# A change to a kernel

A Trainium2 kernel in raw Bass. Each change is traced through the code before it is run; then its result is given, and at the end why.

## The inputs

From the reference program:

~~~python
kernel_name = 'mk_hybrid_d2_jaxref_r8_94bdb5'
~~~

The reference program's inputs, by name, type and shape:

~~~text
L0_attn_a_x: float32 [16, 512, 128]
L0_attn_a_WQ: float32 [128, 128]
L0_attn_a_bQ: float32 [128]
L0_attn_a_WK: float32 [128, 128]
L0_attn_a_bK: float32 [128]
L0_attn_a_WV: float32 [128, 128]
L0_attn_a_bV: float32 [128]
L0_attn_a_WO: float32 [128, 128]
L0_attn_a_bO: float32 [128]
L0_attn_a_rel_pos_table: float32 [511, 16]
L0_attn_b_in_proj_w: float32 [512, 128]
L0_attn_b_conv_w: float32 [256, 4]
L0_attn_b_conv_b: float32 [256]
L0_attn_b_x_proj_w: float32 [40, 256]
L0_attn_b_dt_proj_w: float32 [256, 8]
L0_attn_b_dt_proj_b: float32 [256]
L0_attn_b_A_log: float32 [256, 16]
L0_attn_b_Dp: float32 [256]
L0_attn_b_out_proj_w: float32 [128, 256]
L0_ffn_wf: float32 [128, 128]
L0_ffn_uf: float32 [128, 128]
L0_ffn_bf: float32 [128]
L0_ffn_wi: float32 [128, 128]
L0_ffn_ui: float32 [128, 128]
L0_ffn_bi: float32 [128]
L0_ffn_wc: float32 [128, 128]
L0_ffn_uc: float32 [128, 128]
L0_ffn_bc: float32 [128]
L0_ffn_wo: float32 [128, 128]
L0_ffn_uo: float32 [128, 128]
L0_ffn_bo: float32 [128]
L0_ffn_in_c: float32 [128]
L1_attn_a_Wq: float32 [128, 128]
L1_attn_a_bq: float32 [128]
L1_attn_a_Wl: float32 [128, 32]
L1_attn_a_bl: float32 [32]
L1_attn_a_Wk: float32 [32, 128]
L1_attn_a_bk: float32 [128]
L1_attn_a_Wv: float32 [32, 128]
L1_attn_a_bv: float32 [128]
L1_attn_a_Wo: float32 [128, 128]
L1_attn_a_bo: float32 [128]
L1_attn_b_Wq: float32 [128, 128]
L1_attn_b_Wk: float32 [128, 128]
L1_attn_b_Wv: float32 [128, 128]
L1_attn_b_Wo: float32 [128, 128]
L1_ffn_router_w: float32 [8, 128]
L1_ffn_expert_w1: float32 [8, 512, 128]
L1_ffn_expert_w2: float32 [8, 128, 512]
~~~

## The kernel

This version passes the check below. Parts that the changes do not touch are left out, as marked.

~~~python
import itertools
from contextlib import ExitStack
import concourse.bass as bass
from concourse import mybir
F32 = mybir.dt.float32
BF16 = mybir.dt.bfloat16
I32 = mybir.dt.int32
ds = bass.ds
ALU = mybir.AluOpType
ACT = mybir.ActivationFunctionType
X = mybir.AxisListType.X
P = 128
NB = 16
T = 512
NTOK = NB * T
HEADS, DK = 16, 8
# ... lines 17 to 38 left out
    def sem(self, name):
        self.sems.append(self.nc.alloc_semaphore(self.prefix + name))
        return self.sems[-1]
# ... lines 42 to 204 left out
def layer_norm(core, x, xn, w):
    AHEAD = 2
# ... lines 207 to 229 left out
def recurrent_ffn(core, x, xn, w, bias):
    H = T // 2
    G = 3
    with core.phase() as ph:
# ... lines 234 to 291 left out
        def _(dve):
# ... lines 293 to 298 left out
            with dve.Fori(0, NB) as t:
                for h in range(2):
# ... lines 301 to 303 left out
                    dve.tensor_tensor(kept[:, h], gate[:, h * G], ch, ALU.mult).then_inc(partial, 1)
# ... lines 305 to 308 left out
                    dve.tensor_tensor(ch, kept[:, h], added[:, h], ALU.add).then_inc(c_ready, 1)
# ... lines 310 to 312 left out
            with dve.Fori(0, NB // 2) as i:
                for u in range(2):
                    dve.wait_ge(wo_ready, 2 * i + u + 1)
                    dve.wait_ge(h_ready, 2 * i + u + 1)
                    dve.tensor_tensor(pre[:, u], from_c[:, :], out_ps[:, u], ALU.add).then_inc(pre_ready, 1)
# ... lines 318 to 329 left out
R = 256
# ... lines 331 to 343 left out
class Routing:
# ... lines 345 to 355 left out
        self.rows = ph.sb("rows", [P, RING_ROWS, TOPK, QT, ROW])
# ... lines 357 to 365 left out
        self.best, self.slot = ph.sb("best", [P, TOPK, QT]), ph.sb("slot", [P, TOPK, QT])
# ... lines 367 to 423 left out
        both = [P, TOPK, QT, E]
# ... lines 425 to 434 left out
    def scale_logits(self, eng, m):
        eng.wait_ge(self.rstd_ready, m + 1)
        eng.tensor_tensor(self.logits[:, :, :], self.raw[:, :, P:WIDE],
                          self.rstd[:, :].unsqueeze(2).to_broadcast([P, QT, E]), ALU.mult).then_inc(self.logits_ready, 1)
    def scale_rows(self, eng, m):
# ... lines 440 to 443 left out
        for r in range(TOPK):
            eng.tensor_tensor(self.rows[:, u, r, :, 0:P], self.raw[:, :, 0:P], by, ALU.mult).then_inc(self.raw_read, 1)
        eng.tensor_copy(self.rows[:, u, :, :, P + 1].bitcast(I32), self.tables["home"][:, :, QT * m:QT * m + QT]
                        ).then_inc(self.rows_ready, 1)
    def parts(self, eng, m):
# ... lines 449 to 451 left out
        eng.tensor_scalar(self.part_log[:, 0], self.norm_log[:, :], -1.0, None, ALU.mult).then_inc(self.parts_ready, 1)
    def locate(self, eng, then, m):
# ... lines 454 to 460 left out
        both = [P, TOPK, QT, E]
# ... lines 462 to 464 left out
        eng.tensor_copy(self.index[:, u], self.slot[:, :, :]).then_inc(self.located, 1)
        eng.wait_ge(self.part_ready, m + 1)
        eng.wait_ge(self.rows_ready, m + 1)
        eng.tensor_copy(self.rows[:, u, :, :, P], self.part[:, :, :]).then_inc(self.marked, 1)
    def scatter(self, pool, m, at, to):
# ... lines 470 to 474 left out
        for k in range(at, to):
            r, t = k // QT, k % QT
            pool.indirect_dma_start(self.rows_dram, bass.IndirectOffsetOnAxis(self.index[:, u, r, t:t + 1], 0),
                                    self.rows[:, u, r, t, :], None).then_inc(self.sent[u], 16)
# ... lines 479 to 510 left out
        then(dve.tensor_tensor_scan(out=upto[:, :], data0=self.tables["ones"][:, 0:E], data1=number[:, :], initial=0.0,
                                    op0=ALU.mult, op1=ALU.add))
# ... lines 513 to 530 left out
def run_tiles(core, rows_dram, back_dram, w_dram, ident, plan):
    RAW, WB, YB = 8, 4, 3
    with core.phase() as ph:
# ... lines 534 to 616 left out
        def _(act):
# ... lines 618 to 622 left out
            def bend(j):
                for k in range(BANKS):
                    act.wait_ge(hid_mm, BANKS * j + k + 1)
                    if k == 0 and j >= 2:
                        act.wait_ge(out_mm, j - 1)
                    act.activation(hidden[:, j % 2, k * HB:(k + 1) * HB].rearrange("p f r -> p (f r)"),
                                   hid_ps[:, j % HB, k], ACT.Gelu).then_inc(gelu, 1)
# ... lines 630 to 638 left out
        def _(dve):
            def weigh(j):
# ... lines 641 to 643 left out
                dve.tensor_tensor(y[:, j % YB], out_ps[:, j % 2, 0:R].rearrange("p (c d) -> p c d", c=C),
                                  raw[:, j % RAW, :, P:P + 1].to_broadcast([P, C, P]), ALU.mult).then_inc(weighed, 1)
# ... lines 646 to 659 left out
    S = 2
    with core.phase() as ph:
        back = ph.sb("back", [P, D, 4, TOPK, P])
        pair = ph.sb("pair", [P, S, 4, P])
# ... lines 664 to 705 left out
PLACES = len(Q_PARTS)
ROWS = PLACES * DK
SHIFT_ROWS = 2
MASKED = -1e30
LOWEST = -3e38
def project(core, x, stacks, v_dram, w, first_loads=None):
    latent, rotary = "wl" in w, "cos" in w
    C = 32 if latent else P
    PB, XB = 3, 4
    SIDES = 2 if rotary else 1
    VB = 1 if rotary else 2
    with core.phase() as ph:
        xn = ph.sb("xn", [P, XB, T])
# ... lines 719 to 743 left out
        def _(pe):
            def sides(n):
                pe.wait_ge(norm.normed, n + 1)
                if latent:
                    if n >= 1:
                        pe.wait_ge(lat_read, n)
                    pe.matmul(lat_ps[0:C, :], w["wl"], xn[:, n % XB], start=True, stop=True).then_inc(lat_mm, 1)
# ... lines 751 to 823 left out
        def _(dve):
            def rotated(n, s):
# ... lines 826 to 828 left out
                dve.tensor_tensor(by_cos[:, s], w["cos"], side_ps[:, s, 0], ALU.mult).then_inc(side_read, 1)
                dve.tensor_tensor(by_sin[:, s], w["sin"], side_ps[:, s, 1], ALU.mult).then_inc(side_read, 1)
# ... lines 831 to 836 left out
            def v_of(n):
                buffer_stored(dve, n)
                dve.wait_ge(v_mm, n + 1)
                dve.tensor_tensor(v_sb[:, n % PB].rearrange("p c d -> p (c d)"), w["bv"], v_ps[:, n % VB], ALU.add
# ... lines 841 to 863 left out
        def _(pool):
            def whole_of(n):
                for s in range(2):
# ... lines 867 to 869 left out
                    pool.tensor_tensor(whole[:, s, n % 2], by_cos[:, s], by_sin[:, s], ALU.add
# ... lines 871 to 882 left out
        def _(sp):
            def store(n, u):
                for first, count in STEPS:
                    for s in range(2):
                        dst = stacks[s][n, :, first:first + count]
# ... lines 888 to 890 left out
                sp.dma_start(v_dram[n].rearrange("p c g d -> p (c g d)"), v_sb[:, u].rearrange("p c d -> p (c d)")
# ... lines 892 to 901 left out
def attend(core, x, stacks, v_dram, shift_dram, w, scale, causal, bias=None, routed=None):
    AHEAD = 2
    if causal:
# ... lines 905 to 909 left out
        misc_at = dict(MT=1, OT=3, WO=5, BT=5, RA=5, RB=5)
    else:
# ... lines 912 to 914 left out
        misc_at = dict(MT=1, OT=3, WO=6, BT=7, RA=6, RB=6)
    NTILE = len(tiles)
    tile_width = [sum(width for _, width, _, _ in tile) for tile in tiles]
    tile_at = [sum(tile_width[:i]) for i in range(NTILE)]
    place = {c: tile_at[i] + at for i, tile in enumerate(tiles) for at, _, c, _ in tile}
    RING = 3
    USES_OF_GROUP = 4 * NTILE
    UNROLL = 1 if USES_OF_GROUP % RING == 0 else RING
    FROM, TO = (3 if routed else UNROLL), NB - 1
    GROUPS = 4 * NB
    HALF = P // 2
    BY_DVE, BY_POOL, LATE = set(), set(), None
    EXP_ORDER = list(itertools.product(range(2), range(NTILE)))
# ... lines 928 to 933 stand in the diff
    def dve_no(group, pair, i, r):
        return 2 * len(BY_DVE) * group + 2 * sorted(BY_DVE).index((pair, i)) + r + 1
    def pool_no(group, pair, i, r):
        return 2 * len(BY_POOL) * group + 2 * sorted(BY_POOL).index((pair, i)) + r + 1
    TURNS = [(0, 1)] if causal else [(0,), (1,)]
    def bank(v, g, pair, i, r):
        return (USES_OF_GROUP * (4 * v + g) + 2 * NTILE * pair + 2 * i + r) % RING
    with core.phase() as ph:
        s_q, s_k = ph.sb("s_q", [P, 2, 2, T], BF16), ph.sb("s_k", [P, 2, 2, T], BF16)
        t_q, t_k = ph.sb("t_q", [P, 2, 2, T], BF16), ph.sb("t_k", [P, 2, 2, T], BF16)
        v_raw, v_st = ph.sb("v_raw", [P, 2, 4, 4, DK]), ph.sb("v_st", [P, 2, 4, 4, 32])
        probs = ph.sb("probs", [P, 2, 4, sum(tile_width)])
        row_max = ph.sb("row_max", [P, 2, 2, 2, 4])
        shift = ph.sb("shift", [16, 2, SHIFT_ROWS, P], BF16)
        o_sb = ph.sb("o_sb", [P, T])
        inv = ph.sb("inv", [P, 4, 2 * 4])
        o_n = ph.sb("o_n", [P, 4, HEADS, DK])
# ... lines 951 to 956 stand in the diff
        s_loaded = [ph.sem(f"s_loaded{u}") for u in range(2)]
        t_loaded = [ph.sem(f"t_loaded{u}") for u in range(2)]
        v_loaded = [ph.sem(f"v_loaded{u}") for u in range(2)]
        m_stored = [ph.sem(f"m_stored{u}") for u in range(2)]
        s_mm = ph.sem("s_mm")
        s_read = ph.sem("s_read")
# ... lines 963 to 995 left out
        def exists(b, k):
            return not isinstance(b, int) or 4 * b + k < GROUPS
# ... lines 998 to 1000 left out
        def _(sp):
            def heads_of(src, bb, g, r):
                return src[ds(bb, 1), 4 * DK * g:4 * DK * (g + 1)
                           ].rearrange("a (q r d) i t -> r (a d i) q t", q=2, r=2)[r]
            def load_s(b, k):
                bb, g = spread(b, k)
                for dst, src in ((s_q, stacks[0]), (s_k, stacks[1])):
                    for r in range(2):
                        sp.dma_start(dst[HALF * r:HALF * r + ROWS, g % 2], heads_of(src, bb, g, r)
                                     ).then_inc(s_loaded[g % 2], 16)
            def load_t(no, b, k):
                bb, g = spread(b, k)
                for dst, src in ((t_q, stacks[0]), (t_k, stacks[1])):
                    for r in range(2):
                        sp.dma_start(dst[HALF * r:HALF * r + ROWS, g % 2], heads_of(src, bb, g, r)
                                     ).then_inc(t_loaded[g % 2], 16)
                store_m(no, b, k)
                sp.wait_ge(m_stored[g % 2], 16 * (2 * bb + g // 2) + 16)
                for r in range(2):
                    at = HALF * r + ROWS
                    sp.dma_start(t_q[at:at + SHIFT_ROWS, g % 2].rearrange("r q (c t) -> r (q c) t", c=4),
                                 shift_dram[ds(bb, 1), 4 * g + 2 * r:4 * g + 2 * r + 2
                                            ].rearrange("a q c r t -> (a r) (q c) t")).then_inc(t_loaded[g % 2], 16)
                if not (isinstance(bb, int) and 4 * bb + g < 2):
                    sp.wait_ge(v_ready, 4 * bb + g + 1)
                sp.dma_start(v_raw[:, g % 2].rearrange("p c j d -> p c (j d)"),
                             v_dram[ds(bb, 1), :, :, g].rearrange("a p c d -> (a p) c d")
                             ).then_inc(v_loaded[g % 2], 16)
            def store_m(no, b, k):
                bb, g = spread(b, k)
                sp.wait_ge(misc_read, no + 1)
                sp.dma_start(shift_dram[ds(bb, 1), 4 * g:4 * g + 4].rearrange("a h c r t -> (a h c) r t"),
                             shift[:, g % 2]).then_inc(m_stored[g % 2], 16)
            load_s(0, 0)
            load_s(0, 1)
            sp.wait_ge(s_mm, USES_OF_GROUP)
            load_s(0, 2)
            sp.wait_ge(zeroed, 3)
            load_t(PREPARED, 0, 0)
            def step(b, g):
                n = 4 * b + g
                if exists(b, g + 3):
                    sp.wait_ge(s_mm, USES_OF_GROUP * (n + 1) + USES_OF_GROUP)
                    load_s(b, g + 3)
                if exists(b, g + 1):
                    if not (isinstance(b, int) and n == 0):
                        sp.wait_ge(t_mm, USES_OF_GROUP * n)
# ... lines 1048 to 1060 left out
            if rt:
                rt.fill_tails(sp)
            for u in range(2):
                sp.wait_ge(s_loaded[u], 64 * (GROUPS // 2))
                sp.wait_ge(t_loaded[u], 96 * (GROUPS // 2))
                sp.wait_ge(v_loaded[u], 16 * (GROUPS // 2))
                sp.wait_ge(m_stored[u], 16 * (GROUPS // 2))
        @block.gpsimd
        def _(pool):
            pool.memset(t_k[:, :, :, :], 1.0).then_inc(zeroed, 1)
            pool.memset(v_st[:, :, :, :, :], 0.0).then_inc(zeroed, 1)
            pool.wait_ge(zeroed, 2)
            for two in range(2):
                at = 2 * DK * two + DK
                pool.memset(v_st[:, two, :, :, at:at + 1], 1.0).then_inc(zeroed, 1)
            pool.wait_ge(zeroed, 4)
            pool.sem_inc(v_ready, 2)
            def values(b, g):
                n = 4 * b + g
                pool.wait_ge(v_loaded[g % 2], 16 * (2 * b + g // 2) + 16)
# ... lines 1081 to 1086 stand in the diff
                    j = 2 * pair + r
                    pool.wait_ge(t_copied, pool_no(4 * b + g, pair, i, r))
                    tile = probs[:, g % 2, j, tile_at[i]:tile_at[i] + width]
                    pool.tensor_tensor(tile, tile, bias["t_whole"][:, 4 * g + j, first - c * P:first - c * P + width],
                                       ALU.add).then_inc(t_biased, 1)
            if not rt:
# ... lines 1093 to 1099 left out
            def then(ins):
                no[0] += 1
                ins.then_inc(rt.pool_step, 1)
                pool.wait_ge(rt.pool_step, no[0])
            def stage_x(m, added, read):
                pool.wait_ge(misc_read, added + 1)
# ... lines 1106 to 1127 stand in the diff
                    rt.parts(pool, b - 2)
            rt.locate(pool, then, NB - 3)
            rt.scatter(pool, NB - 3, 0, 8)
            rt.scatter(pool, NB - 2, 0, 8)
            rt.scatter(pool, NB - 1, 0, 8)
            for u in range(RING_ROWS):
                pool.wait_ge(rt.sent[u], 16 * TOPK * QT * (NB // RING_ROWS))
        @block.tensor
        def _(pe):
            pe.sem_inc(pv_mm, 2)
            pe.wait_ge(zeroed, 4)
            def scores_s(b, v, k, pair, i, r):
                bb, g = spread(b, k)
                if pair == 0 and i == 0 and r == 0:
                    pe.wait_ge(s_loaded[g % 2], 64 * (2 * bb + g // 2) + 64)
# ... lines 1143 to 1148 stand in the diff
                mm.then_inc(s_mm, 1)
            def t_bank_free(b, g, pair, i, r):
                back = 2 * NTILE * pair + 2 * i + r - RING
                group = 4 * b + g
                if back < 0:
                    if isinstance(group, int) and group == 0:
                        return
                    back, group = back + USES_OF_GROUP, group - 1
                pair_was, i_was, r_was = back // (2 * NTILE), back % (2 * NTILE) // 2, back % 2
                if (pair_was, i_was) in BY_DVE:
                    pe.wait_ge(biased, dve_no(group, pair_was, i_was, r_was))
                elif (pair_was, i_was) in BY_POOL:
                    pe.wait_ge(t_copied, pool_no(group, pair_was, i_was, r_was))
                else:
                    pe.wait_ge(expd, exp_no(group, pair_was, i_was, r_was))
            def scores_t(b, v, g, pair, i, heads):
                if pair == 0 and i == 0 and 0 in heads:
                    pe.wait_ge(t_loaded[g % 2], 96 * (2 * b + g // 2) + 96)
                banks = [bank(v, g, pair, i, r) for r in range(2)]
                for r in heads:
                    t_bank_free(b, g, pair, i, r)
                for piece, (at, width, c, first) in enumerate(tiles[i]):
                    last = piece == len(tiles[i]) - 1
                    masked = causal and bias is None and first == c * P
                    parts = 3 if bias is not None and (pair, i) not in BY_DVE | BY_POOL else 0
                    out = [t_ps[:, banks[r], at:at + width] for r in range(2)]
                    for r in heads:
                        rows = slice(HALF * r, HALF * r + ROWS + SHIFT_ROWS)
                        mm = pe.matmul(out[r], t_k[rows, g % 2, pair, c * P:(c + 1) * P],
                                       t_q[rows, g % 2, pair, first:first + width],
# ... lines 1179 to 1181 left out
                    for q in range(parts):
                        for k in range(2):
                            for r in heads:
                                rows = slice(HALF * r, HALF * r + HALF)
                                done = q == 2 and k == 1
                                mm = pe.matmul(out[r], bias["flip"][rows, k],
                                               bias["t"][q][rows, k, 2 * g + pair, first - c * P:first - c * P + width],
# ... lines 1189 to 1191 left out
                    for k in range(2 if masked else 0):
                        for r in heads:
                            rows = slice(HALF * r, HALF * r + HALF)
                            mm = pe.matmul(out[r][:, 0:P], w["ident16"][rows, k], w["mask_t"][rows, k],
# ... lines 1196 to 1198 left out
            def pv(b, k, c, at, to):
                n, g = 4 * b + k, k % 4
                if bias is None and causal and c < 3:
                    pe.wait_ge(expd, exp_no(n, 1, c, 1))
                if not causal and c == 0:
                    pe.wait_ge(expd, USES_OF_GROUP * (n + 1))
                if bias is not None and c < 2:
                    pe.wait_ge(expd, min(max(exp_no(n, pair, c, 1) for pair in range(2)), USES_OF_GROUP * GROUPS + 2))
# ... lines 1207 to 1212 left out
                first = c * P if causal else 0
# ... lines 1214 to 1222 left out
            def mt(no, b, k):
                bb, g = spread(b, k)
                if not (isinstance(no, int) and no == 0):
                    use(no)
                pe.wait_ge(s_read, RING + USES_OF_GROUP * (4 * bb + g) + USES_OF_GROUP)
# ... lines 1228 to 1240 left out
            def wo(no):
                use(no)
                pe.matmul(misc[:, :], w["wo"], o_cat[:, :], start=True, stop=True).then_inc(misc_mm, 1)
# ... lines 1244 to 1256 left out
            def step(b, v, g):
                started = 4 * b + g if isinstance(b, int) else 99
                for pair, i in itertools.product(range(2), range(NTILE)):
# ... lines 1260 to 1267 left out
                    if at == misc_at["MT"] and exists(b, g + 1):
# ... lines 1269 to 1271 left out
                    if at == misc_at["WO"] and g == 2 and started >= 4:
                        wo(use_no(b, g, "WO"))
# ... lines 1274 to 1296 left out
            if rt:
                pe.wait_ge(s_read, RING + USES_OF_GROUP * GROUPS)
                rt.count(pe, s_ps[:, 0], NB - 2).then_inc(late_mm, 1)
            ot(end_use("OT3"), NB - 1, 3)
            bt(end_use("BT"))
            wo(end_use("WO"))
# ... lines 1303 to 1308 left out
        def _(act):
# ... lines 1310 to 1327 left out
            def take_late_counts(m):
                act.wait_ge(late_mm, 1)
                act.wait_ge(rt.located, m)
                act.activation(rt.counts[:, :, :, :].rearrange("p k t e -> p (k t e)"),
                               s_ps[:, 0, COUNTS_AT:COUNTS_AT + 2 * QT * E], ACT.Copy).then_inc(rt.counted, 1)
# ... lines 1333 to 1358 left out
                act.wait_ge(misc_mm, 1)
                act.activation(rt.turn_w[:, P:WIDE], misc[:, 0:E], ACT.Copy).then_inc(misc_read, 1)
            def evacuate(b, k, before):
                act.wait_ge(pv_mm, 2 + 4 * b + k + 1)
                if before is not None:
                    act.wait_ge(misc_mm, before + 1)
# ... lines 1365 to 1370 stand in the diff
                        act.wait_ge(t_biased, pool_no(group, pair, i, r))
                    else:
                        act.wait_ge(biased, dve_no(group, pair, i, r))
                    exps = probs[:, group % 2, 2 * pair + r, tile_at[i]:tile_at[i] + tile_width[i]]
                    act.activation(exps, exps, ACT.Exp, scale=scale).then_inc(expd, 1)
# ... lines 1376 to 1381 left out
            def step(b, v, g):
                started = 4 * b + g if isinstance(b, int) else 99
                for pair, i, r in itertools.product(range(2), range(NTILE), range(2)):
                    first = pair == 0 and i == 0 and r == 0
                    if first and causal:
                        evacuate_due(b, g, started)
                    if not (BY_POOL and (pair, i) in BY_DVE):
                        act.wait_ge(t_mm, USES_OF_GROUP * (4 * b + g) + 2 * NTILE * pair + 2 * i + r + 1)
                    if first:
                        act.wait_ge(pv_mm, 4 * b + g + 1)
                    exps = probs[:, g % 2, 2 * pair + r, tile_at[i]:tile_at[i] + tile_width[i]]
                    tile = t_ps[:, bank(v, g, pair, i, r), 0:tile_width[i]]
                    if (pair, i) in BY_POOL:
# ... lines 1395 to 1400 stand in the diff
                        if (pair, i) == (0, 2):
                            exp_added(4 * b + g, 0, 0)
                        if (pair, i) == (1, 1):
                            exp_added(4 * b + g, 0, 1)
                            exp_added(4 * b + g, 1, 0)
                    if first and not causal:
                        evacuate_due(b, g, started)
                    at = NTILE * pair + i
# ... lines 1409 to 1438 left out
            if BY_POOL:
                exp_added(GROUPS - 1, 1, 1)
# ... lines 1441 to 1468 left out
        def _(dve):
            dve.sem_inc(s_read, RING)
            def maxima(b, v, k, pair, i):
                bb, g = spread(b, k)
                for r in range(2):
                    dve.wait_ge(s_mm, USES_OF_GROUP * (4 * bb + g) + 2 * NTILE * pair + 2 * i + r + 1)
                    if causal:
                        dve.sem_inc(s_seen, 1)
                    for at, width, c in s_tiles[i]:
# ... lines 1478 to 1484 stand in the diff
                                                            ALU.add, ALU.max, found)
                        else:
                            read = dve.tensor_reduce(found, scores, X, ALU.max)
                    read.then_inc(s_read, 1)
            def add_bias(b, v, g, pair, i):
                (_, width, c, first), = tiles[i]
                for r in range(2):
                    j = 2 * pair + r
                    dve.wait_ge(t_mm, USES_OF_GROUP * (4 * b + g) + 2 * NTILE * pair + 2 * i + r + 1)
                    if (pair, i) == min(BY_DVE) and r == 0:
                        dve.wait_ge(pv_mm, 4 * b + g + 1)
                    dve.tensor_tensor(probs[:, g % 2, j, tile_at[i]:tile_at[i] + width],
                                      t_ps[:, bank(v, g, pair, i, r), 0:width],
                                      bias["t_whole"][:, 4 * g + j, first - c * P:first - c * P + width], ALU.add
                                      ).then_inc(biased, 1)
            def shift_high(no, b, k):
                bb, g = spread(b, k)
                n = 4 * bb + g
                dve.wait_ge(misc_mm, no + 1)
                if not (isinstance(n, int) and n < 2):
                    dve.wait_ge(m_stored[g % 2], 16 * (2 * bb + g // 2))
                dve.tensor_scalar(shift[:, g % 2, 0], misc[0:16, 0:P], -1.0, None, ALU.mult).then_inc(shift_ready, 1)
            def shift_low(b, k):
                bb, g = spread(b, k)
                dve.wait_ge(shift_ready, 4 * bb + g + 1)
                dve.scalar_tensor_tensor(shift[:, g % 2, 1], misc[0:16, 0:P], -1.0, shift[:, g % 2, 0],
                                         ALU.mult, ALU.subtract).then_inc(misc_read, 1)
# ... lines 1512 to 1514 left out
            def divide(b, k):
                half = k // 2
                dve.wait_ge(inverted, 2 * b + half + 1)
                dve.tensor_tensor(o_n[:, :, 8 * half:8 * half + 8, :], by_head(misc)[:, :, :, 0:DK],
                                  inv[:, :, :].unsqueeze(3).to_broadcast([P, 4, 8, DK]), ALU.mult
                                  ).then_inc(misc_read, 1)
            def by_head(bank):
                return bank[:, :].rearrange("p (c m d) -> p c m d", c=4, m=8)
# ... lines 1523 to 1525 left out
            def add(no, b):
                dve.wait_ge(misc_mm, no + 1)
                dve.scalar_tensor_tensor(tok(x, b), misc[:, :], w["bo"], tok(x, b), ALU.add, ALU.add
                                         ).then_inc(misc_read, 1)
            for k in range(2):
                for pair, i in itertools.product(range(2), range(NTILE)):
# ... lines 1532 to 1535 left out
            def step(b, v, g):
                started = 4 * b + g if isinstance(b, int) else 99
                for pair, i in itertools.product(range(2), range(NTILE)):
                    at = NTILE * pair + i
                    if (pair, i) in BY_DVE:
                        add_bias(b, v, g, pair, i)
                    if exists(b, g + AHEAD):
                        maxima(b, v, g + AHEAD, pair, i)
                    if at == misc_at["MT"] and exists(b, g + 1):
                        shift_high(use_no(b, g, "MT"), b, g + 1)
                    if at == misc_at["MT"] + 1 and exists(b, g + 1):
# ... lines 1547 to 1551 left out
                    if at == misc_at["WO"] and g == 2 and started >= 4:
                        add(use_no(b, g, "WO"), b - 1)
# ... lines 1554 to 1581 left out
            add(end_use("WO"), NB - 1)
# ... lines 1583 to 1590 left out
STATE, RANK, TAPS = 16, 8, 4
# ... lines 1592 to 1602 left out
def relative_bias(core, whole_dram, t_whole, s_bias, flip16, windows, s_windows):
    with core.phase() as ph:
# ... lines 1605 to 1609 left out
        s_mm, s_copied = ph.sem("s_mm"), ph.sem("s_copied")
# ... lines 1611 to 1621 left out
        def _(pe):
            def s_turn(head):
                if head >= 4:
                    pe.wait_ge(s_copied, head - 3)
                pe.matmul(s_turned[:, head % 4], flip16, s_bias[:, head], start=True, stop=True).then_inc(s_mm, 1)
# ... lines 1627 to 1646 left out
        def _(dve):
            dve.tensor_copy(flip[:, :], flip16).then_inc(flip_ready, 1)
            for head in range(HEADS):
                dve.wait_ge(s_mm, head + 1)
                dve.tensor_copy(s_bias[:, head], s_turned[:, head % 4]).then_inc(s_copied, 1)
def mamba_in(core, xn, mamba_dram, c_dram, rows_dram, w):
    OB = 3
    with core.phase() as ph:
# ... lines 1655 to 1676 left out
        def _(pe):
            def x_in(n):
                if n >= 1:
                    pe.wait_ge(x_taken, 4 * n)
                for h in range(2):
                    pe.matmul(x_ps[:, h], w["in_w"][:, h], tok(xn, n), start=True, stop=True).then_inc(x_mm, 1)
            def z_in(n):
                if n >= 1:
                    pe.wait_ge(z_taken, 2 * n)
                for h in range(2):
                    pe.matmul(z_ps[:, h], w["in_w"][:, 2 + h], tok(xn, n), start=True, stop=True).then_inc(z_mm, 1)
# ... lines 1688 to 1754 left out
        def _(dve):
            dve.memset(late[:, :, 0:TAPS - 1], 0.0).then_inc(padded, 1)
            def taps(n, h):
                dve.wait_ge(x_taken, 4 * n + 2 * h + 2)
                for k in range(TAPS - 1):
                    if k:
                        dve.wait_ge(tapped, 6 * n + 3 * h + k)
                    dve.scalar_tensor_tensor(conv[:, h, (k + 1) % 2], late[:, h, k:k + T],
                                             w["conv_w"][:, h, k:k + 1], conv[:, h, k % 2],
                                             ALU.mult, ALU.add).then_inc(tapped, 1)
# ... lines 1765 to 1808 left out
def mamba_scan(core, x, mamba_dram, c_dram, rows_dram, w):
    R = 4
# ... lines 1811 to 1824 left out
    with core.phase() as ph:
# ... lines 1826 to 1828 left out
        small = ph.sb("small", [P, 2, T])
        log1 = ph.sb("log1", [P, 2, T])
        lost = ph.sb("lost", [P, 2, T])
        above = ph.sb("above", [P, 2, T])
        dt, dtx = ph.sb("dt", [P, 2, 2, T]), ph.sb("dtx", [P, 2, 2, T])
        b_sb = ph.sb("b_sb", [P, RB, T])
        room = w["room"].rearrange("p (n t) -> p n t", t=T)
# ... lines 1836 to 2013 left out
        def _(act):
# ... lines 2015 to 2017 left out
            def magnitude(b, u, h):
                act.wait_ge(step_loaded[u], 16 * (b // 2) + 16 if isinstance(b, int) else 8 * (b - u) + 16)
                act.activation(small[:, h], inp[:, u, 4 + h], ACT.Abs).then_inc(soft, 1)
            def decayed(b, h):
                act.wait_ge(soft, 1 + 6 * b + 3 * h + 1)
                act.activation(small[:, h], small[:, h], ACT.Exp, scale=-1.0).then_inc(soft, 1)
            def rounded(b, h):
                act.wait_ge(soft, 1 + 6 * b + 3 * h + 2)
                act.activation(lost[:, h], small[:, h], ACT.Identity, bias=w["one"]).then_inc(back, 1)
# ... lines 2027 to 2030 left out
            def positive(b, u, h):
                act.activation(above[:, h], inp[:, u, 4 + h], ACT.Relu).then_inc(above_ready, 1)
            def logarithm(b, h):
                act.wait_ge(soft, 1 + 6 * b + 3 * h + 2)
                act.activation(log1[:, h], small[:, h], ACT.Ln, bias=w["one"]).then_inc(soft, 1)
# ... lines 2036 to 2093 left out
        def _(pool):
            def scale_input(b, u, h):
# ... lines 2096 to 2098 left out
                pool.tensor_tensor(dtx[:, u, h], dt[:, u, h], inp[:, u, h], ALU.mult).then_inc(dtx_ready, 1)
# ... lines 2100 to 2135 left out
        def _(dve):
# ... lines 2137 to 2140 left out
            dve.tensor_scalar(rate[:, :, :], rate[:, :, :], -1.0, None, ALU.mult).then_inc(rate_ready, 1)
            dve.memset(da[:, :, T:T + 1], 0.0).then_inc(rate_ready, 1)
            for h in range(2):
                dve.tensor_scalar(skip_w[:, h], w["ident"], w["d"][:, h:h + 1], None, ALU.mult).then_inc(skip_ready, 1)
# ... lines 2145 to 2152 left out
            def scan(b, n, first):
# ... lines 2154 to 2157 left out
                dve.tensor_tensor_scan(out=state[:, n % RS], data0=da[:, n % RA], data1=dbx[:, n % R], initial=0.0,
                                       op0=ALU.mult, op1=ALU.add).then_inc(scanned, 1)
            def times_c(b, u, n):
# ... lines 2161 to 2164 left out
                dve.tensor_tensor(by_half(prod[:, prod_slot(u, n)]), by_half(state[:, n % RS]),
                                  c_ps[:, :].unsqueeze(1).to_broadcast([P, 2, T]), ALU.mult).then_inc(prod_ready, 1)
            def gate(b, u):
                for h in range(2):
                    dve.wait_ge(acc_mm, 2 * RP + 2 * D * b + 2 * D - 1 + h)
                    dve.wait_ge(out_mm, b + 1)
                    dve.tensor_tensor(gated[:, h], y_ps[:, h], inp[:, u, 2 + h], ALU.mult).then_inc(gated_ready, 1)
# ... lines 2172 to 2191 left out
SMALL = ("centre", "mean_mat", "eps", "ffn_w", "ffn_bias", "router", "l0_w", "l0_b", "mla_w", "mla_b", "rot_w",
         "latent_w", "latent_b", "latent_kv", "in_w", "conv_w", "conv_b", "x_w", "dt_w", "dt_b", "a_log", "d", "out_w", "one", "mask_row") + SMALL16
def program(nc, a, out, phases=PHASES):
    with ExitStack() as ctx:
        core = Core(nc, ctx)
        def sb(name, shape, dt=F32):
            return ctx.enter_context(nc.sbuf_tensor(name, shape, dt))
        x, xn = sb("x", [P, NTOK]), sb("xn", [P, NTOK])
        small = {}
        loads = []
        for name in SMALL:
            small[name] = sb("c_" + name, list(a[name].shape), BF16 if name in SMALL16 else F32)
            loads.append((small[name].ap(), a[name]))
# ... lines 2205 to 2208 left out
        stacks = [nc.dram_tensor(f"stack_{s}", [NB, P, PLACES, T], BF16).ap() for s in "qk"]
        shift_dram = nc.dram_tensor("shifts", [NB, HEADS, 4, SHIFT_ROWS, P], BF16).ap()
        v_dram = nc.dram_tensor("values", [NB, P, 4, 4, 32], F32).ap()
        masks = {name: small[name][:, :, :] for name in ("ident16", "mask_t")}
        masks["mask_row"] = small["mask_row"][:, :]
        masks["one"] = small["one"][:, 0:1]
# ... lines 2215 to 2217 left out
        masks["ident"] = ident[:, :]
        norm_w = dict(centre=small["centre"][:, :], mean_mat=small["mean_mat"][:, :], eps=small["eps"][:, 0:1])
        rows_dram = nc.dram_tensor("routed_rows", [EMPTY + SPARE * R, ROW], F32).ap()
        back_dram = nc.dram_tensor("weighed_rows", [TOPK * NTOK + FILLS * R, P], F32).ap()
        plan = xn[:, NTOK // 2:NTOK // 2 + 2 * TILES].bitcast(I32).rearrange("p (k j) -> p k j", k=2)
        def routing(empty_now):
            return small["router"][:, :], a, norm_w, rows_dram, plan, xn, empty_now
        for name in phases:
            if name == "norm":
                layer_norm(core, x, xn, norm_w)
            elif name == "ffn0":
                recurrent_ffn(core, x, xn, small["ffn_w"], small["ffn_bias"])
            elif name == "ffn1":
                run_tiles(core, rows_dram, back_dram, a["w12"], ident, plan)
                add_back(core, x, back_dram, ident)
            elif name == "mamba":
                mw = {k: small[k] for k in ("in_w", "conv_w", "conv_b", "x_w", "dt_w", "dt_b", "out_w", "d")}
                mamba_in(core, xn, mamba_dram, c_dram, bc_rows_dram, mw)
                mw.update(a_log=small["a_log"][:, :, :], ident=ident[:, :], one=small["one"][:, 0:1])
                select = xn[0:3 * STATE, :].bitcast(BF16)[:, 0:STATE * P].rearrange("p (s c) -> p s c", c=P)
                mw.update(select=select, select_dram=a["select"], room=xn[:, STATE * P // 2:])
                mamba_scan(core, x, mamba_dram, c_dram, bc_rows_dram, mw)
            elif name == "attn_a0":
                lb = small["l0_b"]
                with core.phase() as ph:
# ... lines 2243 to 2245 left out
                    t_whole = xn[:, :].rearrange("p (h t) -> p h t", h=HEADS)
                    t_bias = [parts[:, j] for j in range(3)]
                    with core.phase() as inner:
                        bv = inner.sb("bv", [P, 4 * P])
                        load_once(core, [(bv[:, :], a["l0_bv"])])
                        lw = small["l0_w"]
                        project(core, x, stacks, v_dram,
                                dict(norm_w, wq=lw[:, 0], wk=lw[:, 1], wv=lw[:, 2], bq=lb[:, 0:1], bk=lb[:, 1:2], bv=bv[:, :]),
                                lambda sp: load_windows(sp, rel_dram, t_bias, s_bias, windows, s_windows))
                    relative_bias(core, whole_dram, t_whole, s_bias, small["flip"][:, :], windows, s_windows)
                    attend(core, x, stacks, v_dram, shift_dram, dict(masks, wo=small["l0_w"][:, 3], bo=lb[:, 2:3]),
                           DK ** -0.5, causal=True,
                           bias=dict(flip=small["flip16"][:, :, :], t=t_bias, t_whole=t_whole, s=s_bias))
            elif name == "attn_a1":
                lw, mb = small["latent_w"], small["mla_b"]
                with core.phase() as ph:
                    bv = ph.sb("bv", [P, 4 * P])
                    load_once(core, [(bv[:, :], a["mla_bv"])])
                    project(core, x, stacks, v_dram, dict(
# ... lines 2265 to 2271 stand in the diff
                    bv, cos, sin = ph.sb("bv", [P, 4 * P]), ph.sb("cos", [P, T]), ph.sb("sin", [P, T])
                    turned = ph.sb("turned", [P, 2, P])
                    load_once(core, [(cos[:, :], a["cos"]), (sin[:, :], a["sin"])], zero=bv, turn=(turned, small["rot_w"]))
                    project(core, x, stacks, v_dram, dict(
                        norm_w, wq=small["rot_w"][:, 0], wk=small["rot_w"][:, 1], wv=small["rot_w"][:, 2],
                        wq_turned=turned[:, 0], wk_turned=turned[:, 1], cos=cos[:, :], sin=sin[:, :], bv=bv[:, :]))
                attend(core, x, stacks, v_dram, shift_dram, dict(masks, wo=small["rot_w"][:, 3], bo=0.0),
                       DK ** -0.5, causal=True, routed=routing(False))
        store_x(core, out, x, ident)
def load_once(core, loads, zero=None, turn=None):
    with core.phase() as ph:
# ... lines 2283 to 2290 left out
        def _(dve):
            if zero is not None:
                dve.memset(zero[:, :], 0.0).then_inc(made, 1)
            if turn is not None:
# ... lines 2295 to 2297 left out
                dve.tensor_scalar(d[:, :, :, 0], s[:, :, :, 1], -1.0, None, ALU.mult).then_inc(made, 1)
                dve.tensor_copy(d[:, :, :, 1], s[:, :, :, 0]).then_inc(made, 1)
def lay_out(inputs):
# ... lines 2301 to 2308 left out
    o["ffn_w"] = c(np.stack([f["L0_ffn_" + n].T for n in ("wf", "uf", "wi", "ui", "wc", "uc", "wo", "uo")], 1))
    o["ffn_bias"] = c(np.stack([f["L0_ffn_" + n] for n in ("bf", "bi", "bc", "bo", "in_c")], 1))
# ... lines 2311 to 2321 left out
    o["nowhere"] = c(TOPK * NTOK + R * np.arange(FILLS)[None, :, None] + C * q[:, None, None] + np.arange(C)[None, None, :]
# ... lines 2323 to 2329 left out
    o["mla_w"] = c(np.stack([f["L1_attn_a_Wq"], f["L1_attn_a_Wo"][lies]], 1))
    o["mla_b"] = c(np.stack([f["L1_attn_a_" + n] for n in ("bq", "bk", "bo")], 1))
# ... lines 2332 to 2340 left out
    above = np.where(i[None, :] > i[:, None], np.float32(MASKED), np.float32(0))
    o["mask_t"] = halves(c(above.T))
    o["mask_row"] = c(np.concatenate([np.zeros((P, T - P), np.float32), above], 1))
# ... lines 2344 to 2367 left out
    rows = np.arange(3 * STATE) % STATE
# ... lines 2369 to 2384 left out
~~~

## The check

Each version is built for the chip and then run in the instruction-level simulator with its race detector on. The run must end, and the outputs must be finite and agree with the reference within bounds. A version can fail by a data race, a semaphore race, a deadlock, NaN or inf, wrong values, a read of memory that it has not written, or a refusal by the build. The simulator fills memory that was never written with NaN and refuses most reads of bytes that still belong to an earlier tile.

## Change 1, to the kernel above

~~~diff
--- before.py
+++ after.py
@@ -928,6 +928,10 @@
     if bias is not None:
         BY_DVE, BY_POOL, LATE = {(1, 0)}, {(0, 0), (0, 1), (1, 1)}, (1, 1)
         EXP_ORDER = [(1, 1), (0, 2), (0, 0), (0, 1), (1, 0), (1, 2)]
+    FOLDED = None if causal else (0, 1)
+    HALF_T = T // 2
+    def s_no(group, pair, i, r):
+        return USES_OF_GROUP * group + 2 * NTILE * pair + 2 * i + r + 1
     def exp_no(group, pair, i, r):
         later = 1 if (pair, i) == LATE else 0
         return USES_OF_GROUP * (group + later) + 2 * EXP_ORDER.index((pair, i)) + r + 1
@@ -951,6 +955,10 @@
         o_cat = ph.sb("o_cat", [P, T])
         tried = ph.sb("tried", [P, RING, T], BF16)
         s_seen = ph.sem("s_seen")
+        k_turned, bent = ph.sem("k_turned"), ph.sem("bent")
+        if FOLDED:
+            k_less = w["room"][:, 0:HALF_T].bitcast(BF16).rearrange("p (u t) -> p u t", u=2)
+            above = w["room"][:, HALF_T:HALF_T + T].rearrange("p (r t) -> p r t", r=2)
         t_ps, s_ps = ph.ps("t_ps", [P, RING, T]), ph.ps("s_ps", [P, RING, T])
         o_ps, misc = ph.ps("o_ps", [P, T]), ph.ps("misc", [P, T])
         zeroed = ph.sem("zeroed")
@@ -1081,6 +1089,17 @@
                 pool.wait_ge(pv_mm, n + 1)
                 at = 2 * DK * (g % 2)
                 pool.tensor_copy(v_st[:, g % 2, :, :, at:at + DK], v_raw[:, g % 2]).then_inc(v_ready, 1)
+            def turn_k(n):
+                if not FOLDED or n >= GROUPS:
+                    return
+                pool.wait_ge(s_loaded[n % 2], 64 * (n // 2) + 64)
+                if n >= 2:
+                    pool.wait_ge(s_mm, USES_OF_GROUP * (n - 1))
+                for r in range(2):
+                    rows = slice(HALF * r, HALF * r + ROWS)
+                    pool.tensor_scalar(k_less[rows, n % 2], s_k[rows, n % 2, FOLDED[0], HALF_T:T], -1.0, None, ALU.mult
+                                       ).then_inc(k_turned, 1)
+                    pool.wait_ge(k_turned, 2 * n + r + 1)
             def add_bias(b, g, pair, i):
                 (_, width, c, first), = tiles[i]
                 for r in range(2):
@@ -1106,22 +1125,28 @@
                 if read is not None:
                     pool.wait_ge(misc_mm, read + 1)
                 pool.tensor_copy(rt.staged_x[:, :], x[:, T * m:T * m + T]).then_inc(rt.x_staged, 1)
+            for n in range(AHEAD + 1):
+                turn_k(n)
             rt.empty_rows(pool)
             for b in range(NB):
                 values(b, 0)
+                turn_k(4 * b + AHEAD + 1)
                 if b >= 3:
                     rt.locate(pool, then, b - 3)
                     rt.scatter(pool, b - 3, 0, 4)
                 values(b, 1)
+                turn_k(4 * b + 1 + AHEAD + 1)
                 if b >= 3:
                     rt.scatter(pool, b - 3, 4, 8)
                 if b >= 2:
                     rt.scale_logits(pool, b - 2)
                     rt.scale_rows(pool, b - 2)
                 values(b, 2)
+                turn_k(4 * b + 2 + AHEAD + 1)
                 if b >= 2:
                     rt.choose(pool, then, b - 2)
                 values(b, 3)
+                turn_k(4 * b + 3 + AHEAD + 1)
                 if b >= 1:
                     stage_x(b - 1, use_no(b, 2, "WO"), use_no(b, 0, "RB") if b >= 2 else None)
                 if b >= 2:
@@ -1143,6 +1168,15 @@
                 pe.wait_ge(s_read, USES_OF_GROUP * (4 * bb + g) + 2 * NTILE * pair + 2 * i + r + 1)
                 slot = bank(v + k // 4, g, pair, i, r)
                 rows = slice(HALF * r, HALF * r + ROWS)
+                if (pair, i) == FOLDED:
+                    pe.wait_ge(k_turned, 2 * (4 * bb + g) + r + 1)
+                    q_of = s_q[rows, g % 2, pair, i * P:(i + 1) * P]
+                    k_of = s_k[rows, g % 2, pair]
+                    pe.matmul(s_ps[:, slot, 0:HALF_T], q_of, k_of[:, HALF_T:T], start=True, stop=True)
+                    pe.matmul(s_ps[:, slot, HALF_T:T], q_of, k_of[:, 0:HALF_T], start=True, stop=False)
+                    pe.matmul(s_ps[:, slot, HALF_T:T], q_of, k_less[rows, g % 2], start=False, stop=True
+                              ).then_inc(s_mm, 1)
+                    return
                 for at, width, c in s_tiles[i]:
                     mm = pe.matmul(s_ps[:, slot, at:at + width], s_q[rows, g % 2, pair, c * P:(c + 1) * P],
                                    s_k[rows, g % 2, pair, 0:width], start=True, stop=True)
@@ -1365,6 +1399,14 @@
                 act.activation(o_sb[:, :], o_ps[:, :], ACT.Copy).then_inc(evacuated, 1)
             if BY_POOL:
                 act.sem_inc(expd, 2)
+            def bend(group, v, r):
+                act.wait_ge(s_mm, s_no(group, *FOLDED, r))
+                if group:
+                    act.wait_ge(s_read, RING + s_no(group - 1, *FOLDED, r))
+                act.activation(above[:, r], s_ps[:, bank(v, group % 4, *FOLDED, r), HALF_T:T], ACT.Relu).then_inc(bent, 1)
+            for group in range(AHEAD if FOLDED else 0):
+                for r in range(2):
+                    bend(group, 0, r)
             def exp_added(group, pair, i):
                 for r in range(2):
                     if (pair, i) in BY_POOL:
@@ -1395,6 +1437,8 @@
                         act.activation(exps, tile, ACT.Copy).then_inc(t_copied, 1)
                     elif (pair, i) not in BY_DVE:
                         act.activation(exps, tile, ACT.Exp, scale=scale).then_inc(expd, 1)
+                    if (pair, i) == FOLDED and exists(b, g + AHEAD):
+                        bend(4 * b + g + AHEAD, v + (g + AHEAD) // 4, r)
                     if BY_POOL and r == 1:
                         if (pair, i) == (0, 1) and started >= 1:
                             exp_added(4 * b + g - 1, 1, 1)
@@ -1478,7 +1522,11 @@
                         slot = bank(v + k // 4, g, pair, i, r)
                         scores = s_ps[:, slot, at:at + width]
                         found = row_max[:, g % 2, r, pair, c:c + 1]
-                        if causal:
+                        if (pair, i) == FOLDED:
+                            dve.wait_ge(bent, 2 * (4 * bb + g) + r + 1)
+                            read = dve.tensor_tensor_reduce(tried[:, slot, 0:HALF_T], s_ps[:, slot, 0:HALF_T], above[:, r],
+                                                            1.0, LOWEST, ALU.add, ALU.max, found)
+                        elif causal:
                             over = (w["mask_row"][:, T - width:T] if bias is None
                                     else bias["s"][:, 4 * g + 2 * pair + r, T - width:T])
                             read = dve.tensor_tensor_reduce(tried[:, slot, at:at + width], scores, over, 1.0, LOWEST,
@@ -2265,7 +2313,8 @@
                         norm_w, wq=small["mla_w"][:, 0], wl=lw[:, :], bl=small["latent_b"][0:32, 0:1],
                         wk=small["latent_kv"][:, 0], wv=small["latent_kv"][:, 1],
                         bq=mb[:, 0:1], bk=mb[:, 1:2], bv=bv[:, :]))
-                attend(core, x, stacks, v_dram, shift_dram, dict(masks, wo=small["mla_w"][:, 1], bo=mb[:, 2:3]),
+                attend(core, x, stacks, v_dram, shift_dram, dict(masks, wo=small["mla_w"][:, 1], bo=mb[:, 2:3],
+                                                                      room=xn[:, NTOK // 2 + T:NTOK // 2 + 3 * T]),
                        DK ** -0.5, causal=False, routed=routing(True))
             elif name == "attn_b1":
                 with core.phase() as ph:
~~~

### Trace

1. The hunks, in order.
 - Setup: `FOLDED = (0, 1)` for the non-causal call only, with `HALF_T = 256` and `s_no`.
 - Allocation: semaphores `k_turned` and `bent`; views `k_less` (bf16) and `above` (fp32) in `w["room"]`.
 - Pool: `turn_k` writes `k_less` from `s_k`. It is called for n = 0, 1, 2, then for n+3 after each `values`.
 - PE: three matmuls replace one for tile (0,1), still with one `s_mm` increment.
 - ACT: `bend` writes `above` from the upper half of the PSUM slot. It runs for groups 0 and 1 up front, then for group n+2 at step n.
 - DVE: `tensor_tensor_reduce` over 256 columns replaces the plain reduce over 512.
 - Call site: `room = xn[:, 4608:5632]`.

2. Is the arithmetic right? Columns 0:256 hold q·k_hi. Columns 256:512 hold q·k_lo − q·k_hi. Relu gives max(lo−hi, 0), and adding q·k_hi gives max(lo, hi). The maximum over 256 columns is therefore the maximum over all 512. Negating bf16 is exact and the sums are fp32, so only rounding differs, and the value feeds the softmax shift. `LOWEST` is −3e38, below any score. Values hold.

3. Do the PSUM bits allow three matmuls in one bank? The second has `start=True`; the Trainium skill's PSUM page says this clears the bits of the whole bank but not the data. Columns 0:256 therefore keep their data, and nothing accumulates there again. The third, `start=False`, follows immediately on 256:512, where the second set the bits, so it adds. All three use one row tile, `HALF * r`, and go in order on PE. Slots of r=0 and r=1 differ: in group 0, uses 2 and 3 (from zero) take slots 2 and 0. This closes.

4. Views: `room` is 1024 fp32 columns. `k_less` takes 0:256, which is 512 bf16, split as 2 × 256. `above` takes 256:768, split as 2 × 256. They are disjoint and in bounds. Stationary `q_of` and moving `k_less[rows, ...]` both start at partition 0 or 64 with `ROWS` rows. Pool reads and writes SBUF only. ACT and DVE read PSUM, and the DVE instruction has one PSUM and one SBUF input. `pool.tensor_scalar` has the form already used in `rt.parts`. All operands are legal.

5. Does someone else own `room`? `plan` starts at column 4096 and `room` at 4608. `TILES` is not printed. `Routing` also receives `xn`, and its placement lines are left out, so an overlap with its tables cannot be excluded from print. No printed line places anything in 4608:5632 during this call. `t_whole` covers it only in attn_a0, an earlier phase. This point remains unseen.

6. `turn_k` against loads. For n=0 it waits `s_loaded[0] >= 64`, which is four DMAs of 16. For n=2 it waits `s_loaded[0] >= 128` and `s_mm >= 16`, so group 0 no longer reads `k_less[:, 0]`. For n=63 it waits 64·31+64 = 2048 on `s_loaded[1]` and `s_mm >= 992`, so group 61 is done. n=64 and above return. Can a later load overwrite `s_k` under Pool's read? Group n+2's load waits for all 16 `s_mm` of group n. PE's matmuls of that group wait `k_turned >= 2n+r+1`, so Pool's reads come first. PE reads `k_less` after the same wait. Ordered.

7. `bend` and `above`. For group 0, r=0, ACT waits `s_mm >= 3`; for r=1, 4. DVE waits `bent >= 1` and 2. For group 1, r=0, ACT waits `s_mm >= 19` and `s_read >= 3+3`, so DVE has consumed use 3 of group 0 before `above[:, 0]` is rewritten. For group 63, `bent` reaches 127 and 128. Does ACT collide with DVE in the bank? DVE touches the slot only after `bent`, while PE refills it after `s_read`, which follows both reads. Same-bank access is serialised.

8. Slot for `bend` in a later step: `bank(v + (g+2)//4, (4b+g+2) % 4, ...)`. With b=5, g=3, group 25: v+1 and g=1, equal to the pair that `maxima` derives from k=5. If b is a runtime value, `group % 4` becomes an expression. `exp_added` already indexes with `group % 2` from `4 * b + g`, and `if group:` would then need to be truthy. The loop lines are left out. `pv` applies `min(max(...))` to counts built from b, which suggests integers or expressions that tolerate such tests. No printed line makes it fail.

9. Deadlock in the prologue? PE needs `k_turned` 1 for use 3. Pool gives it after `s_loaded`, having itself raised `zeroed` to 4. Pool's `turn_k(2)` waits for SP's third load, which waits `s_mm >= 16`. SP does not need Pool's later `empty_rows` before that. For s_mm 16, PE needs `s_read`, DVE needs `bent`, and ACT needs `s_mm`: use 3 can be issued with the initial `RING` credits, and use 6 needs the read of use 3. One earlier ACT wait, `misc_mm >= 1` for `turn_w`, is printed. It is safe if PE issues that preparation before the scores, but that PE order is left out.

10. Deadlock in a middle trip, step n=20. ACT at (0,1,0) first issues its exp, then waits for s-use 3 of group 22. PE's use 3 needs all group 21 reads, made by DVE in step 19, and `k_turned` for 22. Pool turns 22 after `values(19)`, so it does not need step 20's values. PE's t ring lets three uses run ahead: t-use 6 needs exp 3, already issued before `bend`. The s ring needs read 3 only at use 6, in the next tile. No cycle appears.

11. Pool's routing work between turns: after `turn_k(4b+6)`, `stage_x` waits `misc_read` of WO in step (b,2), which precedes step 4b+4, where group 4b+6 is scored. `scale_logits(b-2)` comes after `turn_k(4b+4)`, needed in step 4b+2. The RB use printed for b belongs to (b,0), so that work is available earlier. Other routing waits are partly unseen, but each turn sits directly behind its `values`, before those waits.

12. `tried` was not written in the non-causal call before. Its slot reuse follows the PSUM slot, and a rewrite waits on `s_mm` after `s_read` of the prior use. `row_max` still gets one column per (r, pair, c), and `s_read` still gets one increment per use. PE's late routing count into slot 0 waits for every read. Closed.

13. Weighing: no printed fault. The riskiest new access is ACT's rewrite of `above[:, r]`, closed by `act.wait_ge(s_read, RING + s_no(group - 1, *FOLDED, r))`. The rest of the doubt lies in the unseen `Routing` use of `xn` and the prologue order around `turn_w`. The forecast is a pass.

Verdict before the run: it passes the check (chance of passing: 73 in 100).

### Result

The version failed with a data race.

~~~text
RaceCondition: Serialization hazard (Pool instruction with Q7 core 4 reading SBUF partitions 64-79 then Pool instruction with Q7 core 0 reading SBUF partitions 64-79): the earlier instruction completes at semaphore $144 >= 64 and engine Pool has only waited for $144 >= 0 when the current instruction issues; two Q7 cores both reading, or both writing, the same 16 SBUF partitions at the same time can corrupt data and hang the Pool engine (seen on trn2 hardware). Make the Pool engine wait for the earlier instruction's completion before it issues the current one.
Earlier instruction:
I-27508 :  PL DMACopy out=[dt.float32@routed_rows_set:[[130, 69376], [1, 130]]] in=[dt.float32@p18_rows_set+390:[[2080, 128], [1, 130]], dt.int32@p18_index_set+3:[[16, 128], [1, 1]], R[Pool_last_index_27506]] queue=qPoolDynamic mode=Copy oob_is_err=True cce_op=AluOpType.bypass single_packet=False ant_dge_precooked=False  update:S[p18_sent0]+=16
Current instruction:
I-27516 :  PL TensorScalarPtr wait:S[p18_k_turned]>=33 out=[dt.bfloat16@xn_set+1057792:[[16384, 48], [1, 256]]] in=[dt.bfloat16@p18_s_k_set+131328:[[2048, 48], [1, 256]], -1] op0=AluOpType.mult reverse0=False op1=AluOpType.bypass reverse1=False apply_transpose=False is_tensor_scalar_addr=False is_scalar_tensor_tensor=False is_tensor_tensor_scan=False negate_second_output=False  update:S[p18_k_turned]++1
~~~

## Trying a fix

The message names Pool's fourth scatter of tile 0 (`index` offset 3, `sent[0]` reaching 64) and then `turn_k(16)` with r=1, which waits for `k_turned >= 33`. Group 16 is turned at b=3, just after `rt.scatter(pool, b - 3, 0, 4)` and `values(b, 1)`. The scatter's indices span 128 partitions, so core 4 reads 64-79. The `k_less` instruction starts at partition 64, so its core 0 reads 64-79 of `s_k`. The chain on `k_turned` does not cover an indirect DMA, whose completion is counted on `sent`, which Pool has not awaited. The `rows` slice at `HALF * r` set this off. A repair must make Pool wait for the newest scatter batch before turning. Every turn from group 16 on is exposed, so the wait belongs in `turn_k`. The row strides 16 and 2080 give two ring slots of eight scatters; the slot `m % RING_ROWS` is likely.

~~~diff
--- before.py
+++ after.py
@@ -1096,4 +1096,10 @@
                 if n >= 2:
                     pool.wait_ge(s_mm, USES_OF_GROUP * (n - 1))
+                turn_b, turn_g = (n - AHEAD - 1) // 4, (n - AHEAD - 1) % 4
+                batch = 2 * (turn_b - 3) + min(turn_g, 2) - 1
+                if batch >= 0:
+                    m = batch // 2
+                    pool.wait_ge(rt.sent[m % RING_ROWS],
+                                 16 * TOPK * QT * (m // RING_ROWS) + 8 * TOPK * QT * (batch % 2 + 1))
                 for r in range(2):
                     rows = slice(HALF * r, HALF * r + ROWS)
~~~

Group 16 now waits for `sent[0] >= 64`, group 17 for 128, and group 20 for `sent[1] >= 64`. Later batches follow the same count, and earlier ones were awaited by earlier turns. The k_turned waits order each turn before the next scatter. The DMAs need nothing further from Pool, so the wait should not deadlock. The likely slot rule, the unseen placement of `room` in `xn`, and a later fault hidden by this one remain the risks. Chance of passing: 77 in 100.

The patched version passed the check.

The run bears out the cause and the assumed slot `m % RING_ROWS`, which guesses at left-out lines; the patched version was not run on a chip. The patch cures the fault, since every batch of scatters lands before the next turn. It gives up their overlap with the turn and with Pool's later work. The r=0 half starts at partition 0 and did not need the wait. A repair did not have to be a wait either: the negation could run on an engine other than Pool. No other printed place needs mending.

## Why change 1 failed

A Pool compute instruction's Q7 cores are counted from its start partition, and two cores both reading, or both writing, the same 16 partitions at once are a hazard. Before the change the printed Pool compute instructions started at partition 0, so each core kept the same 16 partitions as in a scatter over all 128, and scatters could stay in flight behind them. A chip is exposed too: the message cites corruption and Pool hangs on trn2, and the Trainium skill's GPSIMD page says consecutive Pool instructions are no barrier between cores.

The trace in hindsight. Step 4 stopped short: it noted that the matmul operands "start at partition 0 or 64", took `pool.tensor_scalar` for "the form already used in `rt.parts`", whose printed operands start at partition 0, and closed with "All operands are legal". Each operand is legal taken alone, and the patched version keeps them. The step tested engine and memory, but not which Q7 core serves partition 64. Step 11 then looked only for waits that could deadlock: "each turn sits directly behind its `values`". It never asked which Pool DMA was still in flight.

Step 13 was wrong to find "no printed fault", since both the slice at `HALF * r` and the scatter before the turn are printed. It named ACT's rewrite of `above` the riskiest new access, and the reported pair does not involve it. The patched version passed with that rewrite, the layout of `room` and the prologue order unchanged, so the doubts that step 13 weighed did not decide the result.

To carry over. When a change adds a Pool instruction or Pool-issued DMA, or changes a start partition, count the Q7 cores of each compute instruction from its start. Then check every Pool instruction or Pool-issued DMA that can be in flight together with the new one, before or after it, for another core on the same 16 partitions, both reading or both writing.
